# A change to a kernel

A Trainium2 kernel in raw Bass. Each change is traced through the code before it is run; then its result is given, and at the end why.

## The inputs

From the reference program:

~~~python
kernel_name = 'mk_xattn_seq_d4_seqx_r4_81c7d5'
~~~

The reference program's inputs, by name, type and shape:

~~~text
x: float32 [16, 256, 256]
ctx_1024: float32 [16, 77, 256]
itok_BxS2_4_31999: int32 [16, 77]
ctxb_2048x64: float32 [16, 77, 64]
L0_xattn_ln1_g: float32 [256]
L0_xattn_ln1_b: float32 [256]
L0_xattn_ln2_g: float32 [256]
L0_xattn_ln2_b: float32 [256]
L0_xattn_ln3_g: float32 [256]
L0_xattn_ln3_b: float32 [256]
L0_xattn_a1_wq: float32 [256, 256]
L0_xattn_a1_wk: float32 [256, 256]
L0_xattn_a1_wv: float32 [256, 256]
L0_xattn_a1_wo: float32 [256, 256]
L0_xattn_a1_bo: float32 [256]
L0_xattn_a2_wq: float32 [256, 256]
L0_xattn_a2_wk: float32 [256, 256]
L0_xattn_a2_wv: float32 [256, 256]
L0_xattn_a2_wo: float32 [256, 256]
L0_xattn_a2_bo: float32 [256]
L0_xattn_ff_w1: float32 [256, 2048]
L0_xattn_ff_b1: float32 [2048]
L0_xattn_ff_w2: float32 [1024, 256]
L0_xattn_ff_b2: float32 [256]
L0_xattn_d_q1: float32 [1]
L0_xattn_d_k1: float32 [1]
L0_xattn_d_v1: float32 [1]
L0_xattn_d_w1: float32 [1]
L0_xattn_d_q2: float32 [1]
L0_xattn_d_k2: float32 [1]
L0_xattn_d_v2: float32 [1]
L0_xattn_d_w2: float32 [1]
L1_xattn_sa_norm_w: float32 [256]
L1_xattn_sa_wq: float32 [256, 256]
L1_xattn_sa_wk: float32 [256, 256]
L1_xattn_sa_wv: float32 [256, 256]
L1_xattn_sa_wo: float32 [256, 256]
L1_xattn_ca_norm_w: float32 [256]
L1_xattn_ca_wq: float32 [256, 256]
L1_xattn_ca_wk: float32 [256, 256]
L1_xattn_ca_wv: float32 [256, 256]
L1_xattn_ca_wo: float32 [256, 256]
L1_xattn_mlp_norm_w: float32 [256]
L1_xattn_w_gate: float32 [256, 1024]
L1_xattn_w_up: float32 [256, 1024]
L1_xattn_w_down: float32 [1024, 256]
L2_xattn_A: float32 [64, 64]
L2_xattn_Bmat: float32 [256, 64]
L2_xattn_Cmat: float32 [64, 256]
L2_xattn_W_in: float32 [256, 256]
L2_xattn_b_in: float32 [256]
L2_xattn_W_qkv: float32 [768, 256]
L2_xattn_b_qkv: float32 [768]
L2_xattn_W_o: float32 [256, 256]
L2_xattn_b_o: float32 [256]
L2_xattn_W_prog: float32 [256, 64]
L2_xattn_b_prog: float32 [256]
L2_xattn_g1: float32 [256]
L2_xattn_beta1: float32 [256]
L2_xattn_g2: float32 [256]
L2_xattn_beta2: float32 [256]
L3_xattn_Wq: float32 [256, 256]
L3_xattn_Wkv: float32 [256, 512]
L3_xattn_Wfc: float32 [256, 256]
L3_xattn_bfc: float32 [256]
L3_xattn_gamma: float32 [256]
L3_xattn_beta: float32 [256]
~~~

## The kernel

This version passes the check below. Parts that the changes do not touch are left out, as marked.

~~~python
from contextlib import ExitStack
import concourse.bass as bass
import concourse.mybir as mybir
from concourse.alu_op_type import AluOpType as ALU
ACT = mybir.ActivationFunctionType
F32 = mybir.dt.float32
BF16 = mybir.dt.bfloat16
X = mybir.AxisListType.X
P = 128
BATCH, TOKENS, D = 16, 256, 256
CTX = 77
KT = D // P
TT = TOKENS // P
STREAMS = 3
LATE = 3
HID = 1024
MT = HID // P
STATE = 64
# ... lines 19 to 22 left out
HOP, DRAIN, SWITCH = 0.05, 0.15, 1.3
# ... lines 24 to 36 left out
        self.wq, self.wk, self.wv, self.wo, self.ln, self.next = wq, wk, wv, wo, ln, nxt
# ... lines 38 to 44 left out
ATTENTIONS = [
# ... lines 46 to 51 left out
A1, A2, SA, CA, MH = ATTENTIONS
# ... lines 53 to 55 left out
RESIDUAL_BIAS = {"ln1": "a1_bo", "ln2": "a2_bo", "ln3": "ff_b2", "lnq": "b_o", "lnu": "b_prog"}
BEFORE = {"ln2": "a1", "ln3": "a2", "sa_n": "geglu", "ca_n": "sa", "mlp_n": "ca", "lnq": "swiglu", "lnu": "mh"}
def table_of(task):
    engine, kind, what = task[0:3]
# ... lines 60 to 62 left out
def dense_of(task):
    _, kind, a, part, p = task
# ... lines 65 to 67 left out
    if kind in ("scores", "weigh"):
# ... lines 69 to 72 left out
def kind_of(task):
    engine, kind, a, _, _ = task
# ... lines 75 to 87 left out
class Plan:
    def __init__(self):
        self.us, self.after, self.fills, self.lag, self.nudges = {}, {}, {}, {}, ()
# ... lines 91 to 98 left out
        for t, before in self.after.items():
# ... lines 100 to 114 left out
        self.banks, self.prior = {}, {}
        at = {t: n for n, t in enumerate(sorted(self.us, key=lambda t: -rest[t]))}
# ... lines 117 to 165 left out
    def keep_busy(self, order):
        tasks = [("tensor", *t) for t in order["tensor"]]
        work = [(self.end[t] - self.us[t], self.end[t], dense_of(t)) for t in tasks]
        takers = {key: taker for t in tasks for key, _, taker in self.fills[t]}
        last, free, first, more = [None] * 8, 0.0, 0, []
        self.idle = {}
        for n, t in enumerate(tasks):
            start = work[n][0]
            while work[first][1] < free - WINDOW:
                first += 1
            more = [m for m in more if m[1] > free - WINDOW]
            when, bank = min((self.end[takers[last[b]]] + HOP if last[b] else 0.0, b) for b in range(8))
            begin = max(free, when)
            room = int(max(0.0, start - begin - SLACK) / FILL)
            if room:
                near = [w for w in work[first:n + 40] if w[0] < start + WINDOW] + more
                count = 0
                while count < room and self.least(near + [(begin, begin + count * FILL, count)], free, start) < ENOUGH:
                    count += 1
                if count:
                    self.idle[t] = bank, last[bank], count
                    more.append((begin, begin + count * FILL, count))
            for key, _, _ in self.fills[t]:
                for b in self.banks[key]:
                    last[b] = key
            free = work[n][1]
# ... lines 192 to 201 left out
def plan():
# ... lines 203 to 206 left out
    def norm(name, p, *before):
# ... lines 208 to 215 left out
        bias = work.add("pool", "bias", name, 0, p, 1.35, x, used) if name in RESIDUAL_BIAS else None
# ... lines 217 to 277 left out
        for half in range(a.halves):
# ... lines 279 to 311 left out
        before = list(before)
# ... lines 313 to 330 left out
    for p in range(BATCH):
# ... lines 332 to 351 left out
        h, bias = norm("lnu", p, x)
# ... lines 353 to 357 left out
def plan3():
    work = Plan()
    last = len(UNITS3) - 1
# ... lines 361 to 393 left out
PLAN, PLAN3 = plan(), plan3()
PLAN.nudges = NUDGES
ORDER, ORDER3 = PLAN.order(), PLAN3.order()
FF1, FF2 = 4096, 8192
class Signal:
    def __init__(self, nc, ctx, name, counts, by=1):
        self.sem, self.name = ctx.enter_context(nc.semaphore(name)), name
        self.counts = counts.setdefault(name, {})
        self.by, self.n = by, 0
    def next(self, key):
        self.n += 1
        self.counts[key] = self.n
        return self.sem, self.by
    def at(self, key):
        return self.sem, self.by * self.counts.get(key, 1)
class Banks:
    def __init__(self, nc, ctx, prefix, counts, psum, signals, work):
        self.full = ctx.enter_context(nc.semaphore(f"{prefix}full"))
        self.jobs = counts.setdefault(prefix + "banks", {})
        self.releases = counts.setdefault(prefix + "releases", {})
        self.work, self.psum, self.signals, self.n = work, psum, signals, 0
    def tile(self, key):
        return self.psum[:, self.work.banks[key][0], :]
# ... lines 417 to 423 left out
    def at(self, key):
        return self.full, self.jobs.get(key, 1)
# ... lines 426 to 428 left out
    def release(self, key):
        name, result = self.releases.get(key, (None, None))
        return name and self.signals[name].at(result)
    def freed_by(self, key):
        return [(self.signals[self.releases[k][0]], self.releases[k][1]) for k in self.work.prior[key] if k in self.releases]
def bcast(ap, shape):
    return ap.broadcast_to(shape)
def build(nc, t, counts):
    with ExitStack() as ctx:
        def sb(name, shape, dt=F32):
            return ctx.enter_context(nc.sbuf_tensor(name, shape, dt))
        signals = {}
        def sig(name, by=1):
            signals[name] = Signal(nc, ctx, name, counts, by)
            return signals[name]
        psum = ctx.enter_context(nc.psum_tensor("psum", [P, 8, 512], F32))
# ... lines 445 to 454 left out
        half = sb("half", [P, 4])
        wb = sb("wb", [P, KT, STATE])
        bb = sb("bb", [STATE, 1])
        a_pad = sb("a_pad", [P, P])
        cw = sb("cw", [P, D])
        pm = sb("pm", [P, BATCH])
# ... lines 461 to 466 left out
        work_ = [sb(f"work{p}", [P, 6144]) for p in range(STREAMS)] * BATCH
# ... lines 468 to 481 left out
        free0 = w[0]
        S = free0[:, 0:4096].rearrange("p (b t) -> p b t", b=BATCH)
        G = free0[:, 4096:8192].rearrange("p (b t) -> p b t", b=BATCH)
# ... lines 485 to 490 left out
        def kB(a, p):
            first, size = (0, KT * TOKENS) if a is A1 else (768, KT * CTX)
# ... lines 493 to 501 left out
        def uT(p):
            return work_[p][0:STATE, 512:768]
# ... lines 504 to 542 left out
        setup_in = ctx.enter_context(nc.semaphore("setup_in"))
        w1_in = ctx.enter_context(nc.semaphore("w1_in"))
        w2_in = ctx.enter_context(nc.semaphore("w2_in"))
        w0_in = [ctx.enter_context(nc.semaphore(f"w0_in{n}")) for n in range(3)]
        consts = ctx.enter_context(nc.semaphore("consts"))
        cmask = ctx.enter_context(nc.semaphore("cmask"))
        setup_v = ctx.enter_context(nc.semaphore("setup_v"))
# ... lines 550 to 555 stand in the diff
        c_loaded = [sig(f"c_loaded{p}", 16) for p in range(STREAMS)]
        r_stored = [sig(f"r_stored{p}", 16) for p in range(STREAMS)]
        turned = [sig(f"turned{n}", 16) for n in range(STREAMS * HELD)]
        u_stored = [sig(f"u_stored{p}", 16) for p in range(STREAMS)]
# ... lines 560 to 590 left out
        def take_bank(eng, banks, key, *needs):
# ... lines 592 to 595 left out
            for need, needed in needs:
                if need in freed and need.counts[freed[need]] > need.counts.get(needed, 0):
                    continue
                freed.pop(need, None)
# ... lines 600 to 605 stand in the diff
                eng.dma_start(cols[:, :], t["cols"]).then_inc(setup_in, 16)
                eng.dma_start(scal[:, :], t["scalars"].partition_broadcast(P)).then_inc(setup_in, 16)
                eng.dma_start(rows[:, :, :], t["rows"].partition_broadcast(P)).then_inc(setup_in, 16)
                eng.dma_start(area(0, 1024, 640), t["w_drive"]).then_inc(setup_in, 16)
                eng.wait_ge(cmask, 2)
                eng.dma_start(a_pad[0:STATE, 0:STATE], t["AT"]).then_inc(setup_in, 16)
                eng.dma_start(cw[:, :], t["cw"]).then_inc(setup_in, 16)
# ... lines 613 to 615 left out
                ctx_all = t["ctx"]
                def load(what, n, b):
# ... lines 618 to 621 left out
                    elif what == "ctx":
# ... lines 623 to 626 left out
                    else:
                        if b >= STREAMS:
                            eng.wait_ge(*r_stored[b % STREAMS].at(b - STREAMS))
                        eng.dma_start(x_res[b][:, :, :], x_all[b]).then_inc(*x_loaded[b % STREAMS].next(b))
                def turn(a, part, p):
# ... lines 632 to 640 left out
                    if a is A1:
                        dst = ptb(p)[:, 8 * i:8 * i + 8, tile * P:(tile + 1) * P]
                    else:
                        dst = ptb2(p)[:, 16 * ft + 8 * i:16 * ft + 8 * i + 8, :]
                    eng.dma_start(dst, rounded_part(a, u, i, p), transpose=True).then_inc(*turned[part_slot(u, i, p)].next((a.name, u, i, p)))
# ... lines 646 to 651 stand in the diff
                eng.memset(ident[:, :], 0.0).then_inc(cmask, 1)
                eng.memset(identb[:, :], 0.0).then_inc(cmask, 1)
                eng.memset(mask16[:, :], 1.0).then_inc(cmask, 1)
                eng.memset(onesp[:, :], 1.0).then_inc(cmask, 1)
                eng.memset(half[:, :], -0.5).then_inc(consts, 1)
# ... lines 657 to 688 left out
                def bias(name, n, p):
# ... lines 690 to 692 left out
                def spread(a, what, p):
                    if what == "q":
                        if a is A1 and p >= STREAMS:
                            eng.wait_ge(*u_stored[p % STREAMS].at(p - STREAMS))
                        eng.sem_inc(passed, 1)
                        eng.wait_ge(*q_ready_v.at((a.name, p)))
                        eng.tensor_scalar(qB(p), temp("q", p), -MAGIC, 1.0, ALU.add, ALU.mult).then_inc(*qB_ready.next((a.name, p)))
# ... lines 700 to 703 left out
                    else:
                        src = kc[:, p % STREAMS, :, :].rearrange("p a b -> p (a b)")
                        if p >= STREAMS:
                            eng.wait_ge(*banks.at(("s", A2.name, len(A2.units) - 1, 1, p - STREAMS)))
# ... lines 708 to 711 left out
                def probs(a, part, p):
# ... lines 713 to 715 left out
                    eng.tensor_tensor(e, e, bcast(rsum[:, stat(p, u, i), :].unsqueeze(2), [P, 8, CTX]), ALU.mult) \
                        .then_inc(*probs_ready_p.next((a.name, u, i, p)))
                def round_off(a, part, p):
# ... lines 719 to 721 left out
                    eng.tensor_scalar(e, e, 1.0, MAGIC, ALU.mult, ALU.add).then_inc(*even.next((a.name, u, i, p)))
# ... lines 723 to 725 left out
                    eng.tensor_scalar(rounded_part(a, u, i, p), e, -MAGIC, 1.0, ALU.add, ALU.mult) \
                        .then_inc(*probs_ready_p.next((a.name, u, i, p)))
                def whole(a, part, p):
# ... lines 729 to 732 left out
                    eng.tensor_scalar(rounded_part(a, u, i, p).rearrange("p (c n) -> p c n", n=P)[:, :, 0:CTX],
                                      e_part(a, u, i, p).rearrange("p (c n) -> p c n", n=CTX), -MAGIC, 1.0, ALU.add, ALU.mult) \
                        .then_inc(*whole_ready.next((a.name, u, i, p)))
# ... lines 736 to 741 stand in the diff
                wd = area(0, 1024, 640)
                for m in range(KT):
                    for k in range(KT):
                        eng.matmul(psum[:, 0, m * STATE:(m + 1) * STATE], wd[:, k * D + m * P:k * D + (m + 1) * P],
                                   wd[:, 512 + k * STATE:512 + (k + 1) * STATE], start=(k == 0), stop=(k == KT - 1))
                for k in range(KT):
                    mm = eng.matmul(psum[0:STATE, 1, 0:1], wd[:, 512 + k * STATE:512 + (k + 1) * STATE],
# ... lines 749 to 826 left out
                def soft_scores(a, part, p):
                    half, tile, i = part
# ... lines 829 to 858 left out
                def scores_t(a, part, p):
                    half, kt, i = part
# ... lines 861 to 935 left out
                def down(name, n, p):
                    w2 = w[0 if name == "geglu" else 1][:, FF2:FF2 + 2048].rearrange("p (m n) -> p m n", m=MT)
# ... lines 938 to 946 left out
                def drive(a, n, p):
                    key = ("u", p)
                    ready(key, (hT_ready, ("lnu", p)))
                    for k in range(KT):
                        mm = eng.matmul(banks.tile(key)[0:STATE, 0:TOKENS], wb[:, k, :], hT[p][:, k, :],
                                        start=(k == 0), stop=(k == KT - 1))
                    mm.then_inc(*banks.filled(key))
                steps = {"norm": norm, "context_keys": context_keys, "context_values": context_values, "keys": keys,
# ... lines 955 to 968 stand in the diff
                eng.wait_ge(setup_in, 96)
                eng.wait_ge(setup_t, 1)
                eng.tensor_copy(wb[:, :, :].rearrange("p a b -> p (a b)"), psum[:, 0, 0:KT * STATE]).then_inc(setup_v, 1)
                eng.reciprocal(qs[:, :, 0:4], scal[:, :].rearrange("p (a c) -> p a c", a=2)).then_inc(setup_v, 1)
                sv = scal[:, :].rearrange("p (a c) -> p a c", a=2)
                eng.tensor_tensor(qs[:, :, 4:5], sv[:, :, 0:1], sv[:, :, 1:2], ALU.mult).then_inc(setup_v, 1)
                eng.tensor_tensor(qs[:, :, 5:6], sv[:, :, 2:3], sv[:, :, 3:4], ALU.mult).then_inc(setup_v, 1)
                eng.wait_ge(setup_v, 4)
                eng.tensor_scalar(qs[:, :, 4:5], qs[:, :, 4:5], float(A1.dh) ** -0.5, None, ALU.mult).then_inc(setup_v, 1)
                eng.wait_ge(cmask, 8)
                eng.wait_ge(consts, 3)
                for j in range(2):
                    eng.reduce_sum(par[:, j:j + 1], mask16[:, j::2], X).then_inc(setup_v, 1)
                    eng.reduce_sum(par[:, 4 + j:5 + j], ident[:, 16 * (1 - j)::32], X).then_inc(setup_v, 1)
                eng.wait_ge(setup_v, 9)
                eng.tensor_scalar(par[:, 2:4], par[:, 0:2], float(SA.dh) ** -0.5, None, ALU.mult).then_inc(setup_v, 1)
                eng.tensor_copy(sel[:, :], bcast(par[:, 5:6], [P, CTX])).then_inc(setup_v, 1)
                eng.wait_ge(setup_v, 11)
                def norm_tiles(name, p):
                    if name == "lnc":
                        return STREAMS + p % STREAMS, CTX, 1, ctok[p][:, :].unsqueeze(1), ctok[p][:, :].unsqueeze(1)
                    src = x_res[p]
                    return p % STREAMS, P, TT, src[:, :, :], xhat[p][:, :, :]
                def moments_of(name, _, p):
                    q, n, tt, src, dst = norm_tiles(name, p)
# ... lines 994 to 1013 left out
                def normalise(name, _, p):
                    q, n, tt, src, dst = norm_tiles(name, p)
# ... lines 1016 to 1061 left out
                def maxima(a, u, p):
# ... lines 1063 to 1072 left out
                    eng.tensor_reduce(m, s, X, ALU.max, negate=True).then_inc(*norm_step.next(("max", a.name, u, i, p)))
                    eng.wait_ge(*norm_step.at(("max", a.name, u, i, p)))
                    if a is A1:
                        eng.scalar_tensor_tensor(out=nbias[:, r, 0:4], in0=m, scalar=qs[:, ATTENTIONS.index(a), 4:5],
                                                 in1=onesp[:, 0:4], op0=ALU.mult, op1=ALU.mult).then_inc(*max_ready.next(("max", a.name, u, i, p)))
# ... lines 1078 to 1083 left out
                def soft_maxima(a, part, p):
                    half, tile, i = part
# ... lines 1086 to 1102 left out
                def shift(a, half, p):
                    key = ("t", a.name, half, p)
                    eng.wait_ge(*banks.at(key))
                    if a is MH:
                        eng.tensor_copy(tn(p).rearrange("p f t -> p (f t)"), banks.tile(key)) \
                            .then_inc(*banks.released(key, shifted, (a.name, half, p)))
                        return
                    for j in range(2):
                        eng.scalar_tensor_tensor(out=qx(p)[:, j, half, :], in0=banks.tile(key)[:, 0:TOKENS],
                                                 scalar=par[:, 4 + j:5 + j], in1=qx(p)[:, j, half, :],
                                                 op0=ALU.mult, op1=ALU.add) \
                            .then_inc(*banks.released(key, shifted, (a.name, half, p) if j else (a.name, half, p, 0)))
                def outputs(a, ft, p):
                    key = ("o", a.name, ft, p)
                    eng.wait_ge(*banks.at(key))
                    if a is MH:
# ... lines 1119 to 1123 left out
                        eng.transpose(rc(p)[:, ft, :], bcast(few.unsqueeze(2), [P, 8, 32])).then_inc(*rc_ready.next((a.name, ft, p)))
# ... lines 1125 to 1143 left out
                def probs(a, part, p):
# ... lines 1145 to 1178 left out
                def hidden(name, m, p):
                    key = ("f", name, m, p)
                    eng.wait_ge(*gate_ready.at((name, m, p)))
                    if name == "geglu":
                        ins = eng.scalar_tensor_tensor(out=actT(p)[:, m, :], in0=banks.tile(key)[:, 0:TOKENS],
                                                       scalar=cols[:, FFB + m:FFB + m + 1], in1=gate(m, p),
                                                       op0=ALU.add, op1=ALU.mult)
                    else:
                        eng.scalar_tensor_tensor(out=gate(m, p), in0=gate(m, p), scalar=1.0, in1=banks.tile(key)[:, 0:TOKENS],
                                                 op0=ALU.add, op1=ALU.mult).then_inc(*gated.next((name, m, p)))
                        eng.wait_ge(*gated.at((name, m, p)))
                        ins = eng.scalar_tensor_tensor(out=actT(p)[:, m, :], in0=gate(m, p), scalar=0.5,
                                                       in1=banks.tile(key)[:, TOKENS:2 * TOKENS], op0=ALU.mult, op1=ALU.mult)
                    ins.then_inc(*banks.released(key, act_ready, (name, m, p)))
                steps = {"moments": moments_of, "normalise": normalise, "context_keys": context_keys,
                         "context_values": context_values, "keys": keys, "queries": queries, "values": values,
                         "maxima": maxima, "shift": shift, "probs": probs, "round": round_off, "outputs": outputs,
# ... lines 1196 to 1201 stand in the diff
                eng.wait_ge(w0_in[0], 16)
                for n, (a, b) in enumerate(((2048, 4096), (4096, 10240))):
                    eng.dma_start(w[0][:, a:b], t["w_l0"][:, a:b]).then_inc(w0_in[n + 1], 16)
# ... lines 1205 to 1207 left out
                eng.activation(bb[:, :], psum[0:STATE, 1, 0:1], ACT.Copy).then_inc(setup_a, 1)
# ... lines 1209 to 1212 left out
                def norm(name, n, p):
# ... lines 1214 to 1220 left out
                    for ft in range(KT):
                        dst = ctxT[:, p % STREAMS, ft, :] if name == "lnc" else hT[p][:, ft, :]
                        eng.activation(dst, banks.tile(key)[:, ft * n:(ft + 1) * n], ACT.Identity,
                                       bias=col(b, ft) if b else 0.0, scale=col(g, ft)) \
# ... lines 1225 to 1246 left out
                def context_keys(a, n, p):
# ... lines 1248 to 1262 left out
                    eng.wait_ge(*kbd_ready.at((A2.name, p)))
# ... lines 1264 to 1266 left out
                def context_values(a, n, p):
# ... lines 1268 to 1273 left out
                    eng.wait_ge(*v_ready_v.at((A2.name, p)))
# ... lines 1275 to 1277 left out
                def keys(a, n, p):
# ... lines 1279 to 1283 left out
                    for j in range(2):
                        eng.activation(kx(a, p)[:, j, :, :].rearrange("p f t -> p (f t)"), banks.tile(key), ACT.Identity,
                                       bias=par[:, 4 + j:5 + j], scale=par[:, j:j + 1]) \
                            .then_inc(*banks.released(key, kT_ready, (a.name, p) if j else (a.name, p, 0)))
                def queries(a, n, p):
# ... lines 1289 to 1293 left out
                    for j in range(2):
                        if a is MH:
                            ins = eng.activation(qT(p)[:, j, :], banks.tile(key)[:, j * TOKENS:(j + 1) * TOKENS], ACT.Identity,
                                                 bias=bqs[:, j:j + 1], scale=float(a.dh) ** -0.5)
# ... lines 1298 to 1315 left out
                def exps(a, u, p):
# ... lines 1317 to 1329 left out
                    for h in range(4):
                        ins = eng.activation(e[:, h * TOKENS:(h + 1) * TOKENS], s[:, h, :], ACT.Exp,
                                             bias=nbias[:, r, h:h + 1], scale=qs[:, ATTENTIONS.index(a), 4:5],
                                             accum_out=sums[:, r, h:h + 1])
                    ins.then_inc(*banks.released(key, exp_done, (a.name, u, i, p)))
                def soft_exps(a, part, p):
                    half, kt, i = part
# ... lines 1337 to 1345 left out
                    eng.activation(pt(n, p)[0:a.kp, :], banks.pair(key)[0:a.kp, :, :].rearrange("p r n -> p (r n)"), ACT.Exp) \
                        .then_inc(*banks.released(key, exp_done, (a.name, half, kt, i, p)))
                def outputs(a, ft, p):
                    key = ("o", a.name, ft, p)
                    eng.wait_ge(*banks.at(key))
                    eng.activation(oT[p][:, ft, :], banks.tile(key)[:, 0:TOKENS], ACT.Identity,
                                   scale=qs[:, ATTENTIONS.index(a), 5:6]) \
                        .then_inc(*banks.released(key, oT_ready, (a.name, ft, p)))
                def hidden(name, m, p):
# ... lines 1355 to 1358 left out
                    if name == "geglu":
                        c = FFB + MT + m
                        ins = eng.activation(gate(m, p), banks.tile(key)[:, TOKENS:2 * TOKENS], ACT.Gelu,
                                             bias=cols[:, c:c + 1])
                    else:
                        ins = eng.activation(gate(m, p), banks.tile(key)[:, 0:TOKENS], ACT.Tanh, scale=0.5)
                    ins.then_inc(*gate_ready.next((name, m, p)))
# ... lines 1366 to 1376 stand in the diff
                res_all = t["res"].rearrange("s b p t d -> (s b) p t d")
                steps = {"norm": norm, "squares": squares_of, "normalise": normalise,
                         "context_keys": context_keys, "context_values": context_values, "keys": keys,
                         "queries": queries, "values": values, "exps": exps, "outputs": outputs,
# ... lines 1381 to 1401 stand in the diff
        kv_in = ctx.enter_context(nc.semaphore("kv_in"))
        kv_full = ctx.enter_context(nc.semaphore("kv_full"))
        kv_taken = ctx.enter_context(nc.semaphore("kv_taken"))
        spare = w[1][:, :]
        def rows_at(n):
            return spare[:, n * TT * D:(n + 1) * TT * D].rearrange("p (t d) -> p t d", t=TT)
        res_in, dec, decb, yhat = ([rows_at(n + k) for k in range(LATE)] * BATCH for n in range(0, 4 * LATE, LATE))
        result = [tiles(area(p, 4096, TT * D), TT) for p in range(LATE)] * BATCH
# ... lines 1410 to 1416 stand in the diff
        kx3 = [k.rearrange("p (j f n) -> p j f n", j=2, f=KT) for k in kx3]
        v3 = [area(n % LATE, 4608 + n // LATE * 256, 256) for n in range(BATCH)]
        wq3, wk3, wv3, wo3 = (w3[:, n * 512:(n + 1) * 512].rearrange("p (k n) -> p k n", k=KT) for n in range(4))
        last3 = len(UNITS3) - 1
        def pt3(b):
# ... lines 1422 to 1427 stand in the diff
        def slot3(u, b):
            return b % LATE * HELD + u % HELD
# ... lines 1430 to 1457 stand in the diff
                        eng.tensor_scalar(kx3[b][:, j, :, :].rearrange("p f n -> p (f n)"), psum[:, 1, 0:KT * CTX], par[:, j:j + 1], None, ALU.mult)
                    eng.tensor_copy(v3[b][0:CTX, :], psum[0:CTX, 1, D:2 * D]).then_inc(kv_taken, 1)
# ... lines 1460 to 1473 stand in the diff
                               stop=True, skip_group_check=True).then_inc(ag_done, 1)
                def idle(bank):
                    eng.matmul(psum[:, bank, 0:BESIDE], beside[:, 0:P], beside[:, 0:BESIDE], start=True, stop=True)
                def keys_of(b, ft):
                    if not b and not ft:
                        eng.wait_ge(kv_in, 16 * BATCH)
# ... lines 1480 to 1482 left out
                    for k in range(KT):
                        eng.matmul(psum[:, 1, ft * CTX:(ft + 1) * CTX], wk3[:, k, ft * P:(ft + 1) * P], ctx3[b][:, k, :],
                                   start=(k == 0), stop=(k == KT - 1))
                def values_of(b, k):
                    mm = eng.matmul(psum[0:CTX, 1, D:2 * D], ctx3[b][:, k, :], wv3[:, k, :], start=(k == 0), stop=(k == KT - 1))
                    if k == KT - 1:
# ... lines 1489 to 1496 stand in the diff
                    elif piece < KT:
                        keys_of(b, piece)
                    else:
                        values_of(b, piece - KT)
            @block.scalar
            def _(eng):
                eng.wait_ge(au_done, 1)
                def step(n):
                    eng.activation(G[0:STATE, :, n + 1], z[0:STATE, n, :], ACT.Silu) \
                        .then_inc(g_ready, 1)
                step(0)
                for n in range(1, TOKENS - 1):
# ... lines 1509 to 1515 stand in the diff
        decT_ready, q3_ready = sig("decT_ready"), sig("q3_ready")
# ... lines 1517 to 1531 stand in the diff
                eng.wait_ge(late_in, 32)
                def state_of(_, n, b):
                    if b >= LATE:
                        eng.wait_ge(*banks3.at(("dec", b - LATE)))
                    at = b
                    eng.tensor_tensor(state[b], S[:, at, :], G[:, at, :], ALU.add).then_inc(*state_ready.next(b))
                def with_bias(_, n, b):
                    eng.wait_ge(*dec_ready.at(b))
                    if b >= LATE:
                        eng.wait_ge(*yhat_ready.at(b - LATE))
                    eng.tensor_tensor(decb[b], dec[b], bcast(rows3[:, 0:1, :], [P, TT, D]), ALU.add) \
                        .then_inc(*decb_ready.next(b))
                def rstds(_, n, b):
                    p = b % LATE
                    eng.wait_ge(*moments3.at(("ms", b)))
                    eng.tensor_tensor(rstd[p][:, :], ms[p][:, :], half[:, 0:TT], ALU.pow).then_inc(*rstd3.next(b))
                def gamma(_, n, b):
# ... lines 1549 to 1551 left out
                    eng.tensor_tensor(result[b], yhat[b], bcast(rows3[:, 1:2, :], [P, TT, D]), ALU.mult) \
# ... lines 1553 to 1561 left out
            def _(eng):
# ... lines 1563 to 1565 left out
                def columns(key, wt, src, n, *needs):
# ... lines 1567 to 1571 left out
                    mm.then_inc(*banks3.filled(key))
                def decoded(_, n, b):
# ... lines 1574 to 1578 left out
                    mm.then_inc(*banks3.filled(key))
                def turn(_, n, b):
# ... lines 1581 to 1586 left out
                    mm.then_inc(*banks3.filled(key))
                def queries(_, n, b):
                    columns(("q", b), wq3, lambda k: hT[b % LATE][:, k, :], TOKENS, (decT_ready, b))
                def scores(_, u, b):
# ... lines 1591 to 1593 left out
                    for j in range(2):
                        for r in range(2):
                            g = slice(64 * i + 32 * r, 64 * i + 32 * r + 32)
                            mm = eng.matmul(banks3.pair(key)[0:CTX, r, j * TOKENS:(j + 1) * TOKENS], kx3[b][g, j, ft, :],
                                            qT3(b)[g, ft, :], start=True, stop=True)
                    mm.then_inc(*banks3.filled(key))
                def weigh(_, ft, b):
                    key = ("o", ft, b)
                    ready(key, (v_scaled, (UNITS3.index((ft, 1)), b)))
                    for h in range(2):
                        for c in range(4):
                            n = ft * 8 + 2 * c + h
                            mm = eng.matmul(banks3.tile(key)[32 * c:32 * c + 32, 0:TOKENS], vs[b][0:CTX, n, 16 - 16 * h:48 - 16 * h],
                                            pt3(b)[0:CTX, n, :], start=(h == 0), stop=(h == 1))
                    mm.then_inc(*banks3.filled(key))
                def out(_, n, b):
                    key = ("y", b)
                    ready(key, (o3_ready, (KT - 1, b)))
                    for tt in range(TT):
                        for k in range(KT):
                            mm = eng.matmul(banks3.tile(key)[:, tt * D:(tt + 1) * D], oT[b % LATE][:, k, tt * P:(tt + 1) * P],
                                            wo3[:, k, :], start=(k == 0), stop=(k == KT - 1))
                    mm.then_inc(*banks3.filled(key))
# ... lines 1617 to 1622 stand in the diff
                def decoded(_, n, b):
                    key = ("dec", b)
                    eng.wait_ge(*r3_loaded[b % LATE].at(b))
                    eng.wait_ge(*banks3.at(key))
                    if b >= LATE:
                        eng.wait_ge(*banks3.at(("decT", b - LATE)))
                    if b >= LATE:
                        eng.wait_ge(*decb_ready.at(b - LATE))
                    eng.tensor_tensor(dec[b].rearrange("p a b -> p (a b)"), res_in[b].rearrange("p a b -> p (a b)"),
                                      banks3.tile(key), ALU.add).then_inc(*banks3.released(key, dec_ready, b))
                def turn(_, n, b):
                    key = ("decT", b)
                    eng.wait_ge(*banks3.at(key))
                    if b >= LATE:
                        eng.wait_ge(*banks3.at(("q", b - LATE)))
                    eng.tensor_copy(hT[b % LATE][:, :, :].rearrange("p a b -> p (a b)"), banks3.tile(key)) \
                        .then_inc(*banks3.released(key, decT_ready, b))
                def maxima(_, u, b):
                    key, r = ("s", u, b), slot3(u, b)
                    eng.wait_ge(*banks3.at(key))
                    eng.tensor_reduce(nmax[0:CTX, r, 0:4], banks3.pair(key)[0:CTX].rearrange("p r (j n) -> p (r j) n", j=2),
                                      X, ALU.max, negate=True).then_inc(*max3_ready.next((u, b)))
                def scale(_, u, b):
# ... lines 1646 to 1650 left out
                    if i == 0:
                        if b >= LATE:
                            eng.wait_ge(*banks3.at(("o", ft, b - LATE)))
# ... lines 1654 to 1656 left out
                def residual(_, n, b):
                    key = ("y", b)
                    eng.wait_ge(*banks3.at(key))
                    eng.wait_ge(*decb_ready.at(b))
                    y = decb[b].rearrange("p a b -> p (a b)")
                    eng.tensor_tensor(y, y, banks3.tile(key), ALU.add).then_inc(*banks3.released(key, y_ready, b))
# ... lines 1663 to 1688 left out
            def _(eng):
                out_all = by_round(t["out"])
                eng.wait_ge(blank, LATE)
                def queries(_, n, b):
                    key = ("q", b)
                    eng.wait_ge(*banks3.at(key))
                    if b >= LATE:
                        eng.wait_ge(*banks3.at(("s", last3, b - LATE)))
                    for ft in range(KT):
                        eng.activation(qT3(b)[:, ft, :], banks3.tile(key)[:, ft * TOKENS:(ft + 1) * TOKENS], ACT.Copy,
                                       scale=0.25).then_inc(*banks3.released(key, q3_ready, (b, ft)))
                def exps(_, u, b):
                    ft, i = UNITS3[u]
                    r, key, h = slot3(u, b), ("s", u, b), heads3(u)
                    if i == 0:
                        if b >= LATE:
                            eng.wait_ge(*banks3.at(("o", ft, b - LATE)))
                    eng.wait_ge(*max3_ready.at((u, b)))
                    s_ = banks3.pair(key)[0:CTX].rearrange("p r (j n) -> p (r j) n", j=2)
                    for n in range(4):
                        ins = eng.activation(pt3(b)[0:CTX, h + n, :], s_[:, n, :], ACT.Exp,
                                             bias=nmax[0:CTX, r, n:n + 1], accum_out=sums[0:CTX, r, n:n + 1])
                    ins.then_inc(*banks3.released(key, exp3_done, (u, b)))
                def outputs(_, ft, b):
                    key = ("o", ft, b)
                    eng.wait_ge(*banks3.at(key))
                    if b >= LATE:
                        eng.wait_ge(*banks3.at(("y", b - LATE)))
                    eng.activation(oT[b % LATE][:, ft, :], banks3.tile(key)[:, 0:TOKENS], ACT.Copy) \
                        .then_inc(*banks3.released(key, o3_ready, (ft, b)))
# ... lines 1719 to 1763 left out
def kernel(**inputs):
# ... lines 1765 to 1768 left out
    def program(counts):
        nc = bacc.Bacc("TRN2", target_bir_lowering=False, num_devices=1, dynamic_dma_scratch_size=1024)
        t = {n[3:]: nc.dram_tensor(n, a.shape, F32, kind="ExternalInput").ap() for n, a in arrays.items()}
        t["res"] = nc.dram_tensor("res", (BATCH // 2, 2, P, TT, D), F32).ap()
        t["drive"] = nc.dram_tensor("drive", (BATCH // 2, 2, STATE, TOKENS), F32).ap()
# ... lines 1774 to 1782 left out
~~~

## The check

Each version is built for the chip and then run in the instruction-level simulator with its race detector on. The run must end, and the outputs must be finite and agree with the reference within bounds. A version can fail by a data race, a semaphore race, a deadlock, NaN or inf, wrong values, a read of memory that it has not written, or a refusal by the build. The simulator fills memory that was never written with NaN and refuses most reads of bytes that still belong to an earlier tile.

## Change 1, to the kernel above

~~~diff
--- before.py
+++ after.py
@@ -550,6 +550,11 @@
         setup_t = ctx.enter_context(nc.semaphore("setup_t"))
         setup_a = ctx.enter_context(nc.semaphore("setup_a"))
         passed = ctx.enter_context(nc.semaphore("passed"))
+        drive_in = ctx.enter_context(nc.semaphore("drive_in"))
+        probs_in = ctx.enter_context(nc.semaphore("probs_in"))
+        mean_step = ctx.enter_context(nc.semaphore("mean_step"))
+        zeroed = ctx.enter_context(nc.semaphore("zeroed"))
+        ctx_probs = free0[STATE:P, 0:BATCH * CTX].rearrange("p (b c) -> p b c", b=BATCH)
         banks = Banks(nc, ctx, "", counts, psum, signals, PLAN)
         x_loaded = [sig(f"x_loaded{p}", 16) for p in range(STREAMS)]
         tok_loaded = [sig(f"tok_loaded{p}", 16) for p in range(STREAMS)]
@@ -600,6 +605,11 @@
                 eng.wait_ge(*need.at(needed))
             for signal, result in freed.items():
                 eng.wait_ge(*signal.at(result))
+        def keep_busy(eng, banks, bank, last, count):
+            if last and banks.release(last):
+                eng.wait_ge(*banks.release(last))
+            for _ in range(count):
+                eng.matmul(psum[:, bank, 0:TOKENS], cw[:, 0:P], cw[:, 0:TOKENS], start=True, stop=True)
         with nc.Block() as block:
             @block.sync
             def _(eng):
@@ -646,6 +656,11 @@
                 steps = {"load": load, "turn": turn}
                 for kind, a, n, p in ORDER["sync"]:
                     steps[kind](a, n, p)
+                eng.wait_ge(*banks.at(("y", A2.name, BATCH - 1)))
+                eng.dma_start(ctx_probs, t["probsT"]).then_inc(probs_in, 16)
+                for p in range(BATCH - 1 - STREAMS, BATCH - 1):
+                    eng.wait_ge(*u_stored[p % STREAMS].at(p))
+                eng.dma_start(S[0:STATE, 0:BATCH - 1, :], t["drive"].rearrange("s p k t -> k (s p) t")[:, 0:BATCH - 1, :]).then_inc(drive_in, 16)
             @block.gpsimd
             def _(eng):
                 eng.memset(a_pad[:, :], 0.0).then_inc(cmask, 1)
@@ -736,6 +751,8 @@
                 steps = {"whole": whole, "rstd": rstds, "bias": bias, "zeros": zeros, "spread": spread, "probs": probs, "round": round_off}
                 for kind, a, n, p in ORDER["pool"]:
                     steps[kind](a, n, p)
+                eng.wait_ge(*banks.at(("y", "geglu", BATCH - 1)))
+                eng.memset(G[:, :, :], 0.0).then_inc(zeroed, 1)
             @block.tensor
             def _(eng):
                 eng.wait_ge(setup_in, 96)
@@ -955,14 +972,9 @@
                          "queries": queries, "values": values, "scores": scores, "turn_max": turn_max,
                          "scores_t": scores_t, "weigh": weigh,
                          "out": out, "hidden": hidden, "down": down, "drive": drive}
-                def keep_busy(bank, last, count):
-                    if last and banks.release(last):
-                        eng.wait_ge(*banks.release(last))
-                    for _ in range(count):
-                        eng.matmul(psum[:, bank, 0:TOKENS], w[0][:, 0:P], w[0][:, 0:TOKENS], start=True, stop=True)
                 for kind, a, n, p in ORDER["tensor"]:
                     if ("tensor", kind, a, n, p) in PLAN.idle:
-                        keep_busy(*PLAN.idle["tensor", kind, a, n, p])
+                        keep_busy(eng, banks, *PLAN.idle["tensor", kind, a, n, p])
                     steps[kind](a, n, p)
             @block.vector
             def _(eng):
@@ -1196,6 +1208,12 @@
                          "residual": residual, "hidden": hidden}
                 for kind, a, n, p in ORDER["vector"]:
                     steps[kind](a, n, p)
+                eng.wait_ge(probs_in, 16)
+                eng.reduce_sum(pm[STATE:P, :], ctx_probs, X).then_inc(mean_step, 1)
+                eng.wait_ge(mean_step, 1)
+                eng.tensor_scalar(pm[STATE:P, :], pm[STATE:P, :], 1.0 / CTX, None, ALU.mult).then_inc(mean_step, 1)
+                eng.wait_ge(mean_step, 2)
+                eng.tensor_copy(S[STATE:P, :, :], bcast(pm[STATE:P, :].unsqueeze(2), [STATE, BATCH, TOKENS])).then_inc(mean_step, 1)
             @block.scalar
             def _(eng):
                 eng.wait_ge(setup_in, 96)
@@ -1366,11 +1384,13 @@
                 def drive(a, n, p):
                     key = ("u", p)
                     eng.wait_ge(*banks.at(key))
-                    eng.activation(uT(p), banks.tile(key)[0:STATE, 0:TOKENS], ACT.Identity, bias=bb[:, 0:1]) \
+                    dst = S[0:STATE, p, :] if p == BATCH - 1 else uT(p)
+                    eng.activation(dst, banks.tile(key)[0:STATE, 0:TOKENS], ACT.Identity, bias=bb[:, 0:1]) \
                         .then_inc(*banks.released(key, uT_ready, p))
                 def store(a, n, p):
                     eng.wait_ge(*uT_ready.at(p))
-                    eng.dma_start(drive_all[p], uT(p)).then_inc(*u_stored[p % STREAMS].next(p))
+                    if p < BATCH - 1:
+                        eng.dma_start(drive_all[p], uT(p)).then_inc(*u_stored[p % STREAMS].next(p))
                     eng.wait_ge(*bias_added.at(("lnu", p)))
                     eng.dma_start(res_all[p], x_res[p][:, :, :]).then_inc(*r_stored[p % STREAMS].next(p))
                 drive_all = t["drive"].rearrange("s b p t -> (s b) p t")
@@ -1381,21 +1401,12 @@
                          "hidden": hidden, "drive": drive, "store": store}
                 for kind, a, n, p in ORDER["scalar"]:
                     steps[kind](a, n, p)
-                for p in range(BATCH - STREAMS, BATCH):
-                    eng.wait_ge(*r_stored[p % STREAMS].at(p))
-                    eng.wait_ge(*u_stored[p % STREAMS].at(p))
-        drive_in = ctx.enter_context(nc.semaphore("drive_in"))
-        probs_in = ctx.enter_context(nc.semaphore("probs_in"))
         late_in = ctx.enter_context(nc.semaphore("late_in"))
-        zeroed = ctx.enter_context(nc.semaphore("zeroed"))
         blank = ctx.enter_context(nc.semaphore("blank"))
-        mean_step = ctx.enter_context(nc.semaphore("mean_step"))
-        probs_spread = ctx.enter_context(nc.semaphore("probs_spread"))
         au_done = ctx.enter_context(nc.semaphore("au_done"))
         ag_done = ctx.enter_context(nc.semaphore("ag_done"))
         g_ready = ctx.enter_context(nc.semaphore("g_ready"))
         z = psum[:, :, :].rearrange("p a (t b) -> p (a t) b", b=BATCH)
-        probs = work_[0][STATE:P, 0:BATCH * CTX].rearrange("p (b c) -> p b c", b=BATCH)
         CHUNK = 512 // BATCH
         BESIDE = 208
         BEGIN, EVERY = 2 * CHUNK, 11
@@ -1410,7 +1421,7 @@
         state = [spare[:, 6144 + n * 256:6400 + n * 256] for n in range(LATE)] * BATCH
         vs = [spare[:, 6912 + n * 768:7680 + n * 768].rearrange("p (h d) -> p h d", h=16) for n in range(LATE)] * BATCH
         beside = spare[:, 9728:9984]
-        ctx3 = [spare[:, n * KT * CTX:(n + 1) * KT * CTX].rearrange("p (k c) -> p k c", k=KT) for n in range(BATCH)]
+        ctx3 = [spare[:, 1536 + n * KT * CTX:1536 + (n + 1) * KT * CTX].rearrange("p (k c) -> p k c", k=KT) for n in range(BATCH)]
         kx3 = [w[2][:, n * 308:(n + 1) * 308] for n in range(6)]
         kx3 += [vpad[p][:, :, :, :].rearrange("p k h d -> p (k h d)")[:, n * 308:(n + 1) * 308] for p in range(LATE) for n in range(3)]
         kx3 += [kcx[p][:, :, :, :].rearrange("p j f n -> p (j f n)") for p in range(1)]
@@ -1422,6 +1433,9 @@
             return tiles(area(b % LATE, 0, 4096), 16)
         def qT3(b):
             return x_res[b % LATE]
+        r3_loaded = [sig(f"r3_loaded{p}", 16) for p in range(LATE)]
+        def by_round(a):
+            return a.rearrange("s b p t d -> (s b) p t d")
         def heads3(u):
             ft, i = UNITS3[u]
             return ft * 8 + 4 * i
@@ -1430,28 +1444,20 @@
         with nc.Block() as block:
             @block.sync
             def _(eng):
-                eng.dma_start(probs, t["probsT"]).then_inc(probs_in, 16)
-                eng.dma_start(S[0:STATE, :, :], t["drive"].rearrange("s p k t -> k (s p) t")).then_inc(drive_in, 16)
                 eng.dma_start(w3, t["w_l3"]).then_inc(late_in, 16)
                 eng.dma_start(rows3, t["rows3"].partition_broadcast(P)).then_inc(late_in, 16)
                 for b in range(BATCH):
                     eng.dma_start(ctx3[b].rearrange("p k c -> p (k c)"), t["ctxT"][b]).then_inc(kv_in, 16)
+                for p in range(BATCH - STREAMS, BATCH):
+                    eng.wait_ge(*r_stored[p % STREAMS].at(p))
+                for b in range(LATE):
+                    eng.dma_start(res_in[b], by_round(t["res"])[b]).then_inc(*r3_loaded[b].next(b))
             @block.gpsimd
             def _(eng):
                 for p in range(LATE):
                     eng.memset(vs[p], 0.0).then_inc(blank, 1)
-                eng.wait_ge(blank, LATE)
-                eng.memset(G[STATE:P, :, :], 0.0).then_inc(zeroed, 1)
             @block.vector
             def _(eng):
-                eng.wait_ge(probs_in, 16)
-                eng.reduce_sum(pm[STATE:P, :], probs, X).then_inc(mean_step, 1)
-                eng.wait_ge(mean_step, 1)
-                eng.tensor_scalar(pm[STATE:P, :], pm[STATE:P, :], 1.0 / CTX, None, ALU.mult).then_inc(mean_step, 1)
-                eng.wait_ge(mean_step, 2)
-                eng.tensor_copy(S[STATE:P, :, :], bcast(pm[STATE:P, :].unsqueeze(2), [STATE, BATCH, TOKENS])) \
-                    .then_inc(probs_spread, 1)
-                eng.memset(G[0:STATE, :, 0:1], 0.0).then_inc(zeroed, 1)
                 for b in range(BATCH):
                     eng.wait_ge(kv_full, b + 1)
                     for j in range(2):
@@ -1460,14 +1466,14 @@
             @block.tensor
             def _(eng):
                 eng.wait_ge(drive_in, 16)
-                eng.wait_ge(probs_spread, 1)
+                eng.wait_ge(mean_step, 3)
+                eng.wait_ge(zeroed, 1)
                 last = TOKENS // CHUNK - 1
-                def preload(c):
-                    eng.matmul(psum[:, c, :], a_pad[:, :], S[:, :, c * CHUNK:(c + 1) * CHUNK].rearrange("p b t -> p t b"),
-                               start=True, stop=True).then_inc(au_done, 1)
-                for c in range(last):
-                    preload(c)
-                eng.wait_ge(zeroed, 2)
+                def preload(c, half):
+                    first = c * CHUNK + half * CHUNK // 2
+                    eng.matmul(psum[:, c, half * TOKENS:(half + 1) * TOKENS], a_pad[:, :],
+                               S[:, :, first:first + CHUNK // 2].rearrange("p b t -> p t b"), start=True, stop=True).then_inc(au_done, 1)
+                preload(0, 0)
                 def step(n):
                     eng.wait_ge(g_ready, n)
                     eng.matmul(z[0:STATE, n, :], a_pad[:, 0:STATE], G[:, :, n], start=False,
@@ -1489,8 +1495,12 @@
                         mm.then_inc(kv_full, 1)
                 for n in range(1, TOKENS - 1):
                     if n == CHUNK + 1:
-                        preload(last)
+                        preload(last, 0)
+                        preload(last, 1)
                     step(n)
+                    if n < 2 * last:
+                        preload(*divmod(n, 2))
+                        continue
                     b, piece = divmod(n - BEGIN, EVERY)
                     if n < BEGIN or b >= BATCH or piece >= 2 * KT:
                         idle(0 if n > CHUNK else last)
@@ -1509,7 +1519,6 @@
                     eng.wait_ge(ag_done, n)
                     step(n)
         banks3 = Banks(nc, ctx, "late_", counts, psum, signals, PLAN3)
-        r3_loaded = [sig(f"r3_loaded{p}", 16) for p in range(LATE)]
         stored = [sig(f"stored{p}", 16) for p in range(LATE)]
         state_ready = sig("state_ready")
         dec_ready, decb_ready = sig("dec_ready"), sig("decb_ready")
@@ -1517,15 +1526,12 @@
         max3_ready, exp3_done, den3, v_scaled = sig("max3_ready"), sig("exp3_done"), sig("den3"), sig("v_scaled")
         o3_ready, y_ready = sig("o3_ready"), sig("y_ready")
         moments3, rstd3, yhat_ready, out_step = sig("moments3"), sig("rstd3"), sig("yhat_ready"), sig("out_step")
-        def by_round(a):
-            return a.rearrange("s b p t d -> (s b) p t d")
         with nc.Block() as block:
             @block.sync
             def _(eng):
                 res_all = by_round(t["res"])
-                for b in range(BATCH):
-                    if b >= LATE:
-                        eng.wait_ge(*dec_ready.at(b - LATE))
+                for b in range(LATE, BATCH):
+                    eng.wait_ge(*dec_ready.at(b - LATE))
                     eng.dma_start(res_in[b], res_all[b]).then_inc(*r3_loaded[b % LATE].next(b))
             @block.gpsimd
             def _(eng):
@@ -1617,6 +1623,8 @@
                 steps = {"dec": decoded, "turn": turn, "queries": queries,
                          "scores": scores, "weigh": weigh, "out": out}
                 for kind, a, n, b in ORDER3["tensor"]:
+                    if ("tensor", kind, a, n, b) in PLAN3.idle:
+                        keep_busy(eng, banks3, *PLAN3.idle["tensor", kind, a, n, b])
                     steps[kind](a, n, b)
             @block.vector
             def _(eng):
~~~

### Trace

**Step 1. Hunks in order.**
- `drive_in`, `probs_in`, `mean_step`, `zeroed` move earlier; `ctx_probs` becomes `free0[64:128, 0:1232]`, inside S.
- `keep_busy` becomes shared, takes `eng` and `banks`, and multiplies `cw` instead of `w[0]`.
- Sync, block 1: loads `ctx_probs`, then S rows 0:64 for batches 0..14.
- Pool, block 1: zeroes all of G.
- Vector, block 1: mean of `ctx_probs` and spread into S rows 64:128.
- Scalar: `drive` of batch 15 writes S directly; `store` skips its DRAM copy; the closing `r_stored`/`u_stored` waits go.
- `ctx3` moves by 1536 columns; `r3_loaded` and `by_round` move up; block 2 loads `res_in` 0..2.
- Block 2 tensor: `preload` is split in halves and mostly runs inside the step loop.
- Block 3: loads start at `LATE`; `PLAN3.idle` is used.

**Step 2. Filler matmuls on `cw`.** Is `cw` written before it is read? `cw` is [128, 256] and its DMA is the sixth increment of `setup_in`; tensor has `eng.wait_ge(setup_in, 96)`, and 6 x 16 = 96. The slices 0:128 and 0:256 fit. Each call waits for the last release of its bank. Whether `PLAN3.idle` is set rests on left-out lines of `order`.

**Step 3. S written in block 1.** Does S still hold live weights? S is columns 0:4096 of `w[0]`; the FF weights start at `FF1 = 4096`. Sync first waits for `("y", A2.name, 15)`. Matmuls complete in program order (the Trainium skill's TensorE page), so every matmul placed before that one has read its weights. The order of `ORDER["tensor"]` is computed in partly hidden lines, but batch 15 is the last one planned.

The drive DMA waits for p = 12, 13, 14 on slots 0, 1, 2. Slot 0 has stores 0, 3, 6, 9, 12, so `at(12)` is 80. All fifteen rows that are read are stored. Batch 15 goes to columns 3840:4096 after `banks.at(("u", 15))`, disjoint from the DMA's columns 0:3840.

**Step 4. Means.** `reduce_sum` follows `probs_in` 16, the scale follows `mean_step` 1, and the spread follows `mean_step` 2. The spread overwrites `ctx_probs` only after the reduction has completed. Its rows 64:128 are free through the same sync wait. Tensor then waits for `mean_step` 3, which is the total of the increments. That closes this chain.

**Step 5. G.** The Pool memset covers columns 4096:8192 after the last geglu `y`. It increments `zeroed` once, and tensor waits for 1. The former second increment is gone together with the wait for 2. GpSimd writes SBUF here, which is legal.

**Step 6. Removed waits and the residual.** Block 1 no longer waits for the last `r_stored`. Sync in block 2 waits for p = 13, 14, 15 before its loads of `res`, and `x_res` is next written by block 3's `queries`. `res_in` takes `spare` columns 0:1536; `ctx3` now takes 1536 to 1536 + 16 x 154 = 4000, so the two are disjoint. `dec` and `decb` overlap `ctx3` but are written only in block 3. `r3_loaded` gets one increment per slot in block 2, and block 3 continues with b = 3 after `dec_ready.at(0)`. The counts agree.

**Step 7. First trips of the split preload.** CHUNK is 512 / 16 = 32 and `last` is 7. `preload(0, 0)` writes bank 0, columns 0:256, times 0..15, and raises `au_done` to 1. Scalar passes `eng.wait_ge(au_done, 1)` and reads z[0:64, 0] in bank 0.

At n = 1 tensor waits for `g_ready` 1, so that read is over. `step(1)` writes z[0:64, 1] in bank 0 and raises `ag_done` to 1. Then `if n < 2 * last: preload(*divmod(n, 2))` gives `preload(0, 1)`: all 128 partitions of bank 0, columns 256:512.

Does anything order this write against scalar's read of z[0:64, 1]? Scalar does `eng.wait_ge(ag_done, 1)` and then reads bank 0, partitions 0:64. Tensor's next wait on scalar is `g_ready` 2, in `step(2)`, after the preload has been issued. Nothing lies between. The bytes differ, but the bank and both quadrants are the same. The Trainium skill's PSUM page states that a TensorE write and a ScalarE read in one bank and quadrant collide even at disjoint columns. The two are unordered, and both start from the completion of the same `step(1)`.

The old code kept clear of this: bank 0 was preloaded whole before `au_done` rose, and `idle(0 if n > CHUNK else last)` keeps the filler off the bank in use.

**Step 8. Written bits.** Does `start=True` for the second half leave the first half accumulating? The PSUM page says that such a matmul clears the bits of the whole 2 KiB bank in the quadrants written. After `preload(0, 1)` the bits of times 2..15 are clear. `step(2)` uses `start=False`, finds them clear, and overwrites z[0:64, 2]. The preloaded drive term is lost through time 15.

A middle trip: n = 2 runs `preload(1, 0)` and n = 3 `preload(1, 1)`, so times 32..47 lose theirs. n = 13 is `preload(6, 1)`, the last inside the loop. At n = 33 `preload(last, 0)` and `preload(last, 1)` do the same to times 224..239. The values stay finite but are wrong for half of the recurrence.

**Step 9. Other banks.** From n = 2 to n = 13 the preloads write banks 1..6 while scalar reads bank 0, so no collision arises there. At n = 33 bank 7 is written while scalar is in bank 1. The trip n = 1 is the only colliding one. Timeliness holds: time 16 needs `preload(0, 1)`, issued at n = 1, and time 32 needs bank 1, filled by n = 3.

**Step 10. Weighing.** The moves of S, G, means and residual close on their waits. Two faults remain in the split preload. The unordered bank 0 accesses at n = 1 are present on every schedule and come first in the run. The cleared bits would give wrong outputs, seen only at the comparison. The forecast is a data race as a PSUM bank conflict, with wrong values next if the detector compares bytes alone.

Verdict before the run: it fails with a data race (chance of passing: 12 in 100).

### Result

The version failed with a data race.

~~~text
PsumBankConflict: PSUM bank conflict (core 0): Activation READ(psum) and the earlier PE WRITE(psum) both use PSUM bank 0, partitions 0-31, and nothing orders them: the earlier instruction is PE instruction #8892 and engine Activation is only synchronized with PE instructions through #8891.
Prior Instruction I-26173 :  PE Matmult out=[dt.float32@psum_set+256:[[4096, 128], [1, 256]]] in=[dt.float32@w_l0_set+16:[[10240, 128], [1, 16], [256, 16]], dt.float32@a_pad_set:[[128, 128], [1, 128]]] start_tensor_calc=True stop_tensor_calc=True tile_size=(128, 128) tile_position=(0, 0)  update:S[au_done]++1
Current Instruction I-26989 : ACT Activation wait:S[ag_done]>=1 out=[dt.float32@w_l0_set+4098:[[10240, 64], [256, 16]]] in=[dt.float32@psum_set+16:[[4096, 64], [1, 16]], 0, 1, 0] func=ActivationFunctionType.Silu  update:S[g_ready]++1
~~~

## Trying a fix

Step 7: PE #8892 is `preload(0, 1)` (`psum_set+256`), issued after #8891, `step(1)`, which raises `ag_done`; the ACT read at `psum_set+16` waits only for that. Bank 0 needs both halves before scalar starts. Step 8's second `start=True` must also go, in every bank.

~~~diff
--- before.py
+++ after.py
@@ -1473,6 +1473,8 @@
                     first = c * CHUNK + half * CHUNK // 2
                     eng.matmul(psum[:, c, half * TOKENS:(half + 1) * TOKENS], a_pad[:, :],
-                               S[:, :, first:first + CHUNK // 2].rearrange("p b t -> p t b"), start=True, stop=True).then_inc(au_done, 1)
+                               S[:, :, first:first + CHUNK // 2].rearrange("p b t -> p t b"), start=(half == 0), stop=True,
+                               skip_group_check=(half == 1)).then_inc(au_done, 1)
                 preload(0, 0)
+                preload(0, 1)
                 def step(n):
                     eng.wait_ge(g_ready, n)
@@ -1499,5 +1501,5 @@
                         preload(last, 1)
                     step(n)
-                    if n < 2 * last:
+                    if 1 < n < 2 * last:
                         preload(*divmod(n, 2))
                         continue
@@ -1511,5 +1513,5 @@
             @block.scalar
             def _(eng):
-                eng.wait_ge(au_done, 1)
+                eng.wait_ge(au_done, 2)
                 def step(n):
                     eng.activation(G[0:STATE, :, n + 1], z[0:STATE, n, :], ACT.Silu) \
~~~

Both bank 0 halves complete before `au_done` reaches 2; trip 1 falls through to `idle(last)`, bank 7, and trips 2 to 13 fill banks 1 to 6 as before. Each second half finds its bits cleared by the first, overwrites and sets them, so `step` accumulates throughout. Later `au_done` increments follow the two counted ones on tensor. The risks are the simulator's treatment of a half without `start`, and block 3, which the failing run never reached. Chance of passing: 83 in 100.

The patched version passed the check.

The run confirms that the patched version passes the check, block 3 included; it was not run on a chip. The patch cures the reported fault and keeps the split. It gives up starting scalar before bank 0's second half, and trip 1 runs a filler instead. The try's "Bank 0 needs both halves before scalar starts" is too strict: the second half could also be issued inside an early `step(n)`, between `eng.wait_ge(g_ready, n)` and the matmul, since scalar's next read waits for that matmul's `ag_done`; this was not run. The `start=(half == 0)` hunk and its `skip_group_check`, a flag that the try adds to the second half, were not tested alone.

## Why change 1 failed

The deciding rule, from the Trainium skill's PSUM page and the message, goes by bank and quadrant: a TensorE write and a ScalarE read there must be ordered even where their bytes differ. Before the change each bank's preload was one matmul, and bank 0 was written before `au_done` could reach 1.

The cleared written bits are a second fault, found from code and not shown by a run. A `start=True` matmul clears the bits of the whole bank in the quadrants it writes, so here, where `step` is still to accumulate onto the first half's columns, only the first half in a bank may carry it.

A chip would be exposed too: the PSUM page reports error 1004 and wrong data for overlapping accesses, and the bit loss needs no overlap.

The trace in hindsight. The forecast of failure was right, and step 7 found the exact pair in the message.

Step 7, false: "both start from the completion of the same `step(1)`". Only scalar waits for that completion; the preload waits for nothing and merely follows `step(1)` in the PE queue.

Step 2, false: "Each call waits for the last release of its bank". The wait is under `if last and banks.release(last)`.

Step 8, false: "the last inside the loop". The two preloads at `n == CHUNK + 1` stand in the same `for`. Its mechanism holds, but "wrong for half of the recurrence" is too narrow, since `step` carries the error on through `G`.

Step 3's reliance on batch 15 coming last, and step 4's free rows, rested on left-out lines; the patched version keeps those moves, and its pass clears them in the simulator only.

To carry over. When a matmul into PSUM is split or moved, check each part by bank and quadrant against every read or write by another engine that nothing orders with it. Check also that no part with `start=True` clears the bits of columns in its bank and quadrants that already hold the data onto which a later matmul is to accumulate.
